# Byte n-gram embedding, three linear-attention layers and top-one expert routing

A Trainium2 kernel in raw Bass, and a series of changes to it. Each change is traced through the code, then its result is given.

Each engine has its own hand-written program, ordered against the others only by semaphores. In the first phase `by_progress` merges the streams of an engine, for each sequence `s` of a pair and half `h` one for the layers and one for embedding and routing (on GpSimd also one for the gathers), by taking the smallest point, which for most points is the running start of the stream plus an offset from the `AT` table; a point below its predecessor is issued directly behind it. Each `(s, h)` works in two of the eight PSUM banks, `bank_a` and `bank_b`, and routes its tokens into one region of `slots` per expert. The second phase loops over four sets `j`: rows arrive in `er[j]`, weights in `ew[2 * j + t]`, the tensor engine runs `turn`, `up` and `down`, ScalarE runs `copy_T` and `relu`, and VectorE runs `normed`, `biased` and `result`. The counts `e_in`, `e_w`, `e_hb`, `e_yp` and `e_ys` order loads, reads and reuse of these buffers.

## The inputs

The reference program's inputs, by name, type and shape:

~~~text
x: int32 [32, 512]
L0_tok_byte_emb: float32 [64, 128]
L0_tok_ngram_emb: float32 [6, 25000, 128]
L0_tok_ngram_gates: float32 [6]
L0_tok_W_enc: float32 [128, 256]
L0_tok_b_enc: float32 [128]
L0_attn_WQ: float32 [3, 4, 128, 32]
L0_attn_WK: float32 [3, 4, 128, 32]
L0_attn_WV: float32 [3, 4, 128, 32]
L0_attn_WG: float32 [3, 128, 128]
L0_attn_WO: float32 [3, 128, 128]
L0_attn_gn_w: float32 [3, 128]
L0_attn_gn_b: float32 [3, 128]
L0_attn_ln1_w: float32 [3, 128]
L0_attn_ln1_b: float32 [3, 128]
L0_attn_ln2_w: float32 [3, 128]
L0_attn_ln2_b: float32 [3, 128]
L0_attn_ffn_w1: float32 [3, 128, 512]
L0_attn_ffn_b1: float32 [3, 512]
L0_attn_ffn_w2: float32 [3, 512, 128]
L0_attn_ffn_b2: float32 [3, 128]
L0_ffn_W1: float32 [8, 128, 256]
L0_ffn_b1: float32 [8, 256]
L0_ffn_W2: float32 [8, 256, 128]
L0_ffn_b2: float32 [8, 128]
L0_ffn_Wg: float32 [128, 8]
L0_ffn_bg: float32 [8]
~~~

## The kernel

This version passes the check below. Parts that the changes do not touch are left out, as marked.

~~~python
from contextlib import ExitStack
import numpy as np
import concourse.bass as bass
from concourse import mybir
F32 = mybir.dt.float32
BF16 = mybir.dt.bfloat16
I32 = mybir.dt.int32
U32 = mybir.dt.uint32
ALU = mybir.AluOpType
ACT = mybir.ActivationFunctionType
AX_X = mybir.AxisListType.X
P = 128
S = 512
CH = S // P
H = 128
HEADS = 4
HD = H // HEADS
LAYERS = 3
FFN = 512
FB = FFN // P
VOCAB = 64
GRAMS = (3, 4, 5, 6, 7, 8)
NG = len(GRAMS)
HASHES = 25000
E = 8
EH = 256
EB = EH // P
DONE = 1 << 20
LATER_GATHERS = (7.05, 12.5, 21.34, 22.17, 59.24, 65.47, 86.1, 94.55, 101.98, 104.91, 113.22, 119.36)
LAGS = ((0.13, 11.99), (28.45, 40.29))
EARLY = ((-15.83, 3.58), (12.53, 32.61))
CLOSING = ((2.51, 3.01), (1.38, 3.83))
AT = {
    "pool rstd1": ((-139.22, 1.25, -0.98), (30.42, 0.23, 2.59)),
    "pool rstd2": ((0.88, 3.18, -0.17), (2.66, -0.51, 1.12)),
    "act norm1_T": ((1.29, 1.52, 2.77), (0.56, 1.08, 1.61)),
    "act v": ((7.66, 6.26, 6.92), (5.21, 4.94, 5.61)),
    "act qkT": ((-16.09, 11.55, 9.1), (9.62, 11.74, 10.73)),
    "act sq": ((18.03, 15.9, 15.93), (17.63, 14.56, 13.21)),
    "act ss1": ((28.36, 25.69, 24.99), (27.65, 28.8, 26.91)),
    "act xn2": ((0.82, 1.45, 1.33), (-109.33, -33.81, -41.77)),
    "act norm2_T": ((-35.85, -42.41, -72.9), (0.78, 0.73, 1.76)),
    "act gelu0": ((5.4, 9.81, 6.31), (6.16, 6.44, 6.42)),
    "act gelu1": ((-134.82, -7.92, -73.48), (-159.26, -94.17, 4.46)),
    "act ss2": ((11.18, 10.89, 95.87), (9.34, 11.76, 29.12)),
    "dve xn1": ((-2.27, 1.45, 0.96), (-2.42, 0.6, 3.33)),
    "dve rope": ((5.9, 7.87, 6.39), (6.56, 6.62, 8.53)),
    "dve sw": ((10.38, -58.69, -49.78), (4.29, 8, -64.65)),
    "dve kv": ((14.11, 12.21, 9.36), (10.93, 11.19, 9.28)),
    "dve mask0": ((16.65, 14.05, 14.9), (16.67, 15.68, 10.8)),
    "dve mask1": ((-1.7, -33.72, -32.34), (-36.06, -32.27, 11.41)),
    "dve ms": ((19.48, 19.3, 20.55), (21.98, 21.81, 20.47)),
    "dve z": ((27.16, 24.15, 22.82), (27.06, 24.88, 22.94)),
    "act spread": ((22.14, 20.49, 22.99), (20.35, 21.05, 19.83)),
    "pe rT_y": ((24.3, 23.2, 23.08), (24.48, 23.38, 22.64)),
    "pool gr": ((24.96, 21.64, 24.88), (24.83, 21.82, 18.14)),
    "pool rstd0": ((51.77,), (57.67,)),
    "pool rstd": ((62.57,), (70.51,)),
    "pool rstd_r": ((16.97,), (7.01,)),
    "dve y1": ((29.04, 29.69, 26.66), (29, 26.27, 26.21)),
    "dve x": ((13.9, 11.06, 16.58), (10.52, 12.38, 13.63)),
    "pe norm1_T": ((2.64, 2.69, 3.1), (1.32, 1.29, 2.19)),
    "pe proj": ((6.17, 5.01, 5.6), (5.91, 4.82, 6.75)),
    "pe qkT": ((9.33, 8.8, 7.51), (8.91, 9.87, 9.3)),
    "pe kv": ((11.45, -17.31, -1.51), (-4.56, -26.85, -12.82)),
    "pe scores": ((16.13, 11.83, 10), (13.06, 13.16, 11.05)),
# ... lines 67 to 93 left out
TILE = 512
TC = TILE // P
SETS = 4
SUB = 256
SC = SUB // P
EPS = 1e-5
ROW = H + 4
NORMS = 2 * LAYERS
OWN = NORMS - 1
APART = 0.35
WIDE = H + 1
LT_COLS = 4 * H + WIDE + FFN + FB * WIDE
EXPERT_COLS = EH + EB * H + EB + H
def columns(widths):
    at, out = 0, {}
    for name, width in widths:
        out[name] = slice(at, at + width)
        at += width
    return out, at
CONST, CONST_COLS = columns([
# ... lines 114 to 117 left out
PARAM, PARAM_COLS = columns([
# ... lines 119 to 121 left out
LW, _ = columns([("qk", 2 * H), ("v", H), ("g", H), ("o", WIDE), ("w1", FFN), ("w2", FB * WIDE)])
EW, _ = columns([("w1", EH), ("w2", EB * H), ("b1", EB), ("b2", H)])
def constants(n_tokens):
# ... lines 125 to 134 left out
    sign = np.tile([-1.0, 1.0], half)
# ... lines 136 to 158 left out
def tower_program(nc, x, gram_table, layer_w, params, consts, expert_w, out):
# ... lines 160 to 168 left out
    slots = nc.dram_tensor("routed_rows", (E * region + TILE, ROW), F32, kind="Internal").ap()
    with ExitStack() as ctx:
        def sb(name, shape, dt=F32):
            return ctx.enter_context(nc.sbuf_tensor(name, shape, dt))
        def sem(name):
            return ctx.enter_context(nc.semaphore(name))
        def two(make, name, *a):
            return [make(f"{name}{s}", *a) for s in range(2)]
        def halves(name):
            return [[sem(f"{name}{st}_{h}") for h in range(2)] for st in range(2)]
# ... lines 179 to 193 left out
        def const(name):
            return con[:, CONST[name]]
        def param(name, k=None, width=1):
            a = par[:, PARAM[name]]
            return a if k is None else a[:, k * width:(k + 1) * width]
# ... lines 199 to 206 left out
        X = two(sb, "X", [P, CH, WIDE + 1])
# ... lines 208 to 220 left out
        V = two(sb, "V", [P, CH, H])
# ... lines 222 to 231 left out
        A = [hid[s][:, :, :, :].rearrange("p h (c x) (y q) -> p h c (x y) q", c=2, q=P) for s in range(2)]
# ... lines 233 to 248 left out
        def lent(buf, at, shape, dt=F32):
            flat_buf = buf[:, :, :] if len(buf.shape) == 3 else buf[:, :, :, :].rearrange("p a c n -> p (a c) n")
            flat_buf = flat_buf.rearrange("p a n -> p (a n)")
            n = int(np.prod(shape))
            v = flat_buf[:, at:at + n]
            v = v if dt == F32 else v.bitcast(dt)
            return v if len(shape) == 1 else v.rearrange("p (a n) -> p a n", a=shape[0])
        GP = NG * P
# ... lines 257 to 280 left out
        psum = ctx.enter_context(nc.psum_tensor("psum", [P, 8, 512], F32))
        def bank(s, k):
            return psum[:, 4 * s + k, :]
        def chunks(ap):
            return ap.rearrange("p (c n) -> p c n", c=CH)
        s_con, s_par, s_lw, s_x = sem("con_loaded"), sem("par_loaded"), sem("lw_loaded"), sem("x_loaded")
# ... lines 287 to 349 left out
        def each_set(name):
            return [sem(f"{name}{j}") for j in range(SETS)]
# ... lines 352 to 363 left out
        def nth(it, per, k):
            return it * per + (k + 1)
        def wait_apart(eng, signal, value, carrier):
            eng.wait_ge(signal, value)
            eng.sem_inc(carrier, 1)
        ATTEND, FEED = 29.8, 14.4
        FIRST, EMBED, ROUTE = 20, 70.6, 62
        def one_by_one(lag, *parts):
            start = lag
            for part, length in parts:
                for point in part:
                    yield start + point
                start += length
        def by_progress(*streams):
            at = [next(stream) for stream in streams]
            while min(at) < DONE:
                n = at.index(min(at))
                at[n] = next(streams[n], DONE)
        def sequences(s, h, attend, feed):
            for it in range(pairs):
                for l in range(LAYERS):
                    yield attend(it, s, l, h), ATTEND
                    yield feed(it, s, l, h), FEED
        def early(part, after=0):
            for point in part:
                yield after + APART * point
        def beside(s, h, embed, route):
            yield early(embed(0, s, h)), FIRST + ROUTE + LAGS[s][h] - EARLY[s][h]
            for it in range(pairs):
                if it + 1 < pairs:
                    yield embed(it + 1, s, h), EMBED
                    yield route(it, s, h), ROUTE if it + 2 < pairs else ROUTE + EMBED
                else:
                    yield early(route(it, s, h), CLOSING[s][h]), 0
        def main_program(embed, attend, feed, route, *others):
            streams = [(s, h, LAGS[s][h]) for s in range(2) for h in range(2)]
            by_progress(*[one_by_one(lag + FIRST, *sequences(s, h, attend, feed)) for s, h, lag in streams],
                        *[one_by_one(EARLY[s][h], *beside(s, h, embed, route)) for s, h, _ in streams],
                        *[one_by_one(EARLY[s][h], *other(s, h)) for s, h, _ in streams for other in others])
        def at(name, h, l=0):
            return AT[name][h][l]
        def pads_done(group):
            groups = range(group % 2, group + 1, 2)
            blocks = sum(4 if g == 0 else 2 - (2 * g + 3 > n_tokens // TILE) for g in groups)
            return 16 * (E * blocks + (group % 2 == 0))
        def half_chunks(h):
            return range(2 * h, 2 * h + 2)
        CS = [slice(2 * h, 2 * h + 2) for h in range(2)]
        TS = [slice(2 * h * P, (2 * h + 2) * P) for h in range(2)]
        def wide(ap):
            return ap[:, 0:2 * WIDE].rearrange("p (c n) -> p c n", n=WIDE)
        def bank_a(s, h):
            return bank(s, 2 * h)
        def bank_b(s, h):
            return bank(s, 2 * h + 1)
        @block.sync
        def _(sp):
            def padded(row):
                return slots[row:row + TILE, :].rearrange("(p c) w -> p c w", p=P)
            def pad_block(block, group):
                for e in range(E):
                    sp.dma_start(padded(e * region + block * TILE), pad[:, :, :]).then_inc(e_pad[group % 2], 16)
            sp.wait_ge(s_p, 1)
            sp.dma_start(xi[0:rows, 0:P], x[0:batches, :].rearrange("b (q t) -> (b q) t", t=P)).then_inc(s_x, 16)
            sp.dma_start(xi[0:rows - 1, P:P + 7],
                         x[0:batches, :].rearrange("b (q t) -> (b q) t", t=P)[1:rows, 0:7]).then_inc(s_x, 16)
            sp.dma_start(con[:, :], consts).then_inc(s_con, 16)
            sp.dma_start(par[:, :], params).then_inc(s_par, 16)
            sp.dma_start(lw[:, :, :], layer_w.rearrange("l p n -> p l n")).then_inc(s_lw, 16)
            for s in range(2):
                sp.dma_start(xb[s][:, :], x[s:s + 1, :].partition_broadcast(P)).then_inc(x_in[s], 16)
            sp.wait_ge(s_hash_f, 5)
            for block in range(4):
                pad_block(block, 0)
            sp.dma_start(padded(E * region), pad[:, :, :]).then_inc(e_pad[0], 16)
            for it in range(1, pairs):
                if it > 1:
                    sp.wait_ge(e_pad[it % 2], pads_done(it - 2))
                for s in range(2):
                    if 2 * it + 2 + s <= n_tokens // TILE:
                        pad_block(2 * it + 2 + s, it)
                    sp.wait_ge(hot[s], nth(it - 1, 2, 1))
                    sp.dma_start(xb[s][:, :], x[it * 2 + s:it * 2 + s + 1, :].partition_broadcast(P))\
                      .then_inc(x_in[s], 16)
            for s in range(2):
                sp.wait_ge(x_in[s], 16 * pairs)
            def load_rows(off, j, t):
                sp.dma_start(er[j][:, SC * t:SC * (t + 1), :],
                             slots[off, :].rearrange("(c p) w -> p c w", p=P)).then_inc(e_in[j], 16)
            def load_weights(ex, j, t):
                sp.dma_start(ew[2 * j + t], expert_w[ex, :, :].rearrange("a p n -> (a p) n")).then_inc(e_w[j], 16)
            def first_weights(j):
                for t in range(2):
                    load_weights(slice(2 * j + t, 2 * j + t + 1), j, t)
            for h in range(2):
                sp.wait_ge(acc_step[1][h], pairs * NG)
            for j in range(2):
                first_weights(j)
            for h in range(2):
                sp.wait_ge(acc_step[0][h], pairs * NG)
            sp.wait_ge(y_p[0], nth(pairs * LAYERS - 1, 2, 1))
            for j in range(2, SETS):
                first_weights(j)
            for s in range(2):
                sp.wait_ge(r_done[s], 16 * CH * pairs)
            for group in (pairs - 2, pairs - 1):
                sp.wait_ge(e_pad[group % 2], pads_done(group))
            for j in range(SETS):
                for t in range(2):
                    e = 2 * j + t
                    load_rows(slice(e * region, e * region + SUB), j, t)
            sp.wait_ge(e_sched, 1)
            def next_rows(it, j):
                sp.wait_ge(e_hb, nth(it, SETS, j))
                for t in range(2):
                    off = sp.value_load(sched[0:1, 0, bass.ds(it * 2 * SETS + (2 * j + t), 1)],
                                        min_val=0, max_val=E * region)
                    load_rows(bass.ds(off, SUB), j, t)
            def next_weights(it, j):
                sp.wait_ge(e_yp, nth(it, SETS, j))
                for t in range(2):
                    ex = sp.value_load(sched[0:1, 1, bass.ds(it * 2 * SETS + (2 * j + t), 1)],
                                       min_val=0, max_val=E - 1)
                    load_weights(bass.ds(ex, 1), j, t)
            with sp.Fori(0, units // SETS) as it:
                next_rows(it, 0)
                for j in range(1, SETS):
                    next_rows(it, j)
                    next_weights(it, j - 1)
                next_weights(it, SETS - 1)
            for j in range(SETS):
                sp.wait_ge(e_in[j], (units // SETS + 1) * 32)
                sp.wait_ge(e_w[j], (units // SETS + 1) * 32)
        @block.gpsimd
        def _(pool):
            pool.memset(xi[:, :], 0).then_inc(s_p, 1)
            r24, r12 = pow(1 << 40, 1, HASHES), pow(1 << 20, 1, HASHES)
            for k, v in enumerate((r24, r12, -HASHES)):
                last = pool.memset(mult_i[:, k:k + 1], v)
            last.then_inc(s_p, 1)
            pool.wait_ge(s_p, 2)
            def times(k):
                return mult_i[:, k:k + 1].to_broadcast([P, NG * P])
            def flat(a):
                return a.rearrange("p g n -> p (g n)")
            pool.wait_ge(s_hash_f, 1)
            pool.tensor_tensor(flat(mod_i[0]), flat(mod_i[0]), times(0), ALU.mult)
            pool.tensor_tensor(flat(mod_i[1]), flat(mod_i[1]), times(1), ALU.mult).then_inc(s_p, 1)
# ... lines 512 to 521 left out
            def link(ins):
                step[0] += 1
                ins.then_inc(s_pool, 1)
                pool.wait_ge(s_pool, step[0])
            def gathered(it, s, h):
                for n in range(2 * NG):
                    yield (1.25 * n - 15, 4.2 * n, LATER_GATHERS[n])[min(it, 2)]
                    if n == 0 and it:
                        pool.wait_ge(acc_step[s][h], it * NG)
                    g, c = n // 2, 2 * h + n % 2
                    at = (it * 2 + s) * CH + c
                    pool.indirect_dma_start(grams[s][:, g, c, :], None, gram_table,
                                            bass.IndirectOffsetOnAxis(ap=idx_all[:, g, at:at + 1], axis=0))\
                        .then_inc(g_done[s][h], 16)
            def gathers(s, h):
                for it in range(pairs):
                    yield gathered(it, s, h), (FIRST + LAGS[s][h] - EARLY[s][h], 72, 3 * (ATTEND + FEED))[min(it, 2)]
            def norm_rstd(it, s, k, h):
                pool.wait_ge(n_ss[s][h], nth(it, OWN, k))
                pool.tensor_tensor(rstd[s][:, CS[h]], ss[s][:, CS[h]], const("half")[:, 0:2], ALU.pow)\
                    .then_inc(n_rstd[s][h], 1)
            def rstd_in_place(ap):
                return pool.tensor_tensor(ap, ap, const("half")[:, 0:2].unsqueeze(2), ALU.pow)
            def embed(it, s, h):
                yield at("pool rstd0", h)
                pool.wait_ge(x0_mom[s], nth(it, 2, h))
                rstd_in_place(side_mom[s][:, CS[h], 1:2]).then_inc(x0_scale[s], 1)
                yield at("pool rstd", h)
                pool.wait_ge(x0_ss[s], nth(it, 2, h))
                pool.tensor_tensor(rstd0[s][:, CS[h]], ss0[s][:, CS[h]], const("half")[:, 0:2], ALU.pow)\
                    .then_inc(x0_r[s], 1)
            def attend(it, s, l, h):
                if l:
                    yield at("pool rstd1", h, l)
                    norm_rstd(it, s, 2 * l - 1, h)
                yield at("pool gr", h, l)
                n = CH * HEADS // 2
                c = slice(h * n, (h + 1) * n)
                pool.wait_ge(y_ms[s], nth(it * LAYERS + l, 2, h))
                pool.tensor_tensor(gr[s][:, c], ms[s][:, c], const("half")[:, 0:n], ALU.pow).then_inc(y_r[s], 1)
            def feed(it, s, l, h):
                yield at("pool rstd2", h, l)
                norm_rstd(it, s, 2 * l, h)
# ... lines 565 to 575 left out
            for s in range(2):
                for h in range(2):
                    pool.wait_ge(g_done[s][h], pairs * (16 * NG * 2))
            with pool.Fori(0, units // SETS) as it:
                for j in range(SETS):
# ... lines 581 to 585 left out
            for j in range(SETS):
                pool.wait_ge(e_out[j], (units // SETS) * (16 * TC))
        @block.scalar
        def _(act):
            act.wait_ge(s_par, 16)
            act.activation(gate[:, :], param("gates"), ACT.Tanh, scale=0.5).then_inc(s_gate_t, 1)
            def embed(it, s, h):
                yield at("act accT", h)
                act.wait_ge(accT_p[s], nth(it, 2, h))
                act.activation(side_T[s][:, TS[h]], bank_b(s, h)[:, 0:2 * P], ACT.Copy).then_inc(accT_s[s], 1)
                yield at("act h0", h)
                act.wait_ge(h0_p[s], nth(it, 2, h))
                act.activation(h0[s][it % 2][:, CS[h], :], chunks(bank_b(s, h))[:, 0:2, :], ACT.Copy).then_inc(h0_s[s], 1)
                yield at("act ss0", h)
                act.wait_ge(x0_s[s], nth(it, 2, h))
                square_sums(ss0, squares0, X0, s, h, x0_ss[s])
            def square_sums(dst, scratch, src, s, h, ready):
                for c in half_chunks(h):
                    last = act.activation(scratch[s][:, c, :], src[s][:, c, 1:], ACT.Square, scale=float(H) ** -0.5,
                                          accum_out=dst[s][:, c:c + 1])
                last.then_inc(ready, 1)
            def norm_apply(s, h, src, scale):
                for c in half_chunks(h):
                    last = act.activation(xn[s][:, c, :], src[s][:, c, 1:WIDE], ACT.Copy, scale=scale[s][:, c:c + 1])
                last.then_inc(n_out[s][h], 1)
            def norm_T(it, s, k, h, src, w, b):
                act.wait_ge(xT_p[s][h], nth(it, NORMS, k))
                act.activation(xT[s][:, TS[h]], src[:, 0:2 * P], ACT.Identity, bias=b, scale=w).then_inc(xT_s[s][h], 1)
            def attend(it, s, l, h):
# ... lines 615 to 628 left out
                yield at("act sq", h, l)
                act.wait_ge(y_p[s], nth(k, 2, h))
                act.activation(sq[s][:, CS[h], :], chunks(bank_a(s, h))[:, 0:2, :], ACT.Square)
                act.activation(zp[s][:, TS[h]], bank_a(s, h)[:, 0:2 * P], ACT.Copy, scale=param("gn_w", l))\
                   .then_inc(y_sq[s], 1)
                yield at("act spread", h, l)
                n = CH * HEADS // 2
                act.wait_ge(y_r[s], nth(k, 2, h))
                act.activation(xn[s][:, CS[h], :].rearrange("p c (n d) -> p (c n) d", d=HD),
                               gr[s][:, h * n:(h + 1) * n].unsqueeze(2).to_broadcast([P, n, HD]), ACT.Copy)\
                   .then_inc(y_rb[s], 1)
                yield at("act ss1", h, l)
                act.wait_ge(y1_s[s], nth(k, 2, h))
                square_sums(ss, squares, Y1, s, h, n_ss[s][h])
            def feed(it, s, l, h):
                k = it * LAYERS + l
                yield at("act xn2", h, l)
                act.wait_ge(n_rstd[s][h], nth(it, OWN, 2 * l))
# ... lines 647 to 649 left out
                for m in range(2):
# ... lines 651 to 656 left out
                    last.then_inc(f_s[s], 1)
                if l < LAYERS - 1:
                    yield at("act ss2", h, l)
                    act.wait_ge(x_s[s], nth(k, 2, h))
                    square_sums(ss, squares, X, s, h, n_ss[s][h])
            def route(it, s, h):
                yield at("act rT", h)
                act.wait_ge(rT_p[s], nth(it, 2, h))
                act.activation(side_T[s][:, TS[h]], bank_b(s, h)[:, 0:2 * P], ACT.Copy).then_inc(rT_s[s], 1)
            main_program(embed, attend, feed, route)
            def copy_T(it, j):
                act.wait_ge(e_T, nth(it, SETS, j))
                act.activation(exT[j][:, :], bank(j % 2, 0), ACT.Copy).then_inc(e_xT, 1)
            def relu(it, j):
                for b in range(EB):
                    act.wait_ge(e_hp, nth(it, SETS * EB, EB * j + b))
                    for t in range(2):
                        c = slice(SUB * t, SUB * (t + 1))
                        last = act.activation(eh[j][:, b, c], bank(j % 2, 1 + b)[:, c], ACT.Relu,
                                              bias=ew[2 * j + t][:, EW["b1"]][:, b:b + 1])
                    last.then_inc(e_hs, 1)
            for j in (0, 1):
                copy_T(0, j)
            with act.Fori(0, units // SETS) as it:
                relu(it, 0)
                copy_T(it, 2)
                relu(it, 1)
                copy_T(it, 3)
                relu(it, 2)
                copy_T(it + 1, 0)
                relu(it, 3)
                copy_T(it + 1, 1)
        @block.vector
        def _(dve):
            step = [0]
            def link(ins):
                step[0] += 1
                ins.then_inc(s_v, 1)
                dve.wait_ge(s_v, step[0])
            dve.wait_ge(s_x, 32)
            link(dve.tensor_copy(xf, xi[:, :]))
            def byte(j):
                return xf[:, j:j + P]
            low = [k for k, n in enumerate(GRAMS) if n < 8]
            for k in low:
                last = dve.tensor_scalar(hv[:, k, :], byte(GRAMS[k] - 1), 256.0 ** (GRAMS[k] - 1), None, ALU.mult)
            for j in range(4):
                last = dve.tensor_scalar(lane[:, j, :], byte(j + 4), 256.0 ** (j + 4), None, ALU.mult)
# ... lines 705 to 719 left out
            def reduce_mod(dst, src):
                link(dve.tensor_scalar(quot_i, src, 1.0 / HASHES, None, ALU.mult))
                link(dve.tensor_copy(quot, quot_i))
                return dve.scalar_tensor_tensor(dst, quot, -float(HASHES), src, ALU.mult, ALU.add)
            for n, shift in enumerate((40, 20)):
                link(dve.tensor_scalar(limb_i, hv, 2.0 ** -shift, None, ALU.mult))
# ... lines 726 to 734 left out
            link(dve.tensor_copy(hv, mod_i[0]))
            link(dve.tensor_scalar(quot, hv, 0.0, float(HASHES), ALU.is_lt, ALU.mult))
            link(dve.tensor_tensor(hv, hv, quot, ALU.add))
            link(dve.tensor_scalar(quot, hv, float(HASHES), -float(HASHES), ALU.is_ge, ALU.mult))
# ... lines 739 to 750 left out
            dve.tensor_copy(idx_all[:, 4:6, 0:rows],
                            psum[:, 1, 0:2 * P].rearrange("p (g n) -> p g n", g=2)[:, :, 0:rows]).then_inc(s_hash_f, 1)
            dve.wait_ge(s_gate_t, 1)
            link(dve.scalar_tensor_tensor(gate[:, :], gate[:, :], 1.0, const("gram_scale"), ALU.add, ALU.mult))
# ... lines 755 to 777 left out
            def centred(w):
                link(dve.tensor_reduce(w[:, :, 0:1], w[:, :, 1:], axis=AX_X, op=ALU.add))
                link(dve.tensor_scalar(w[:, :, 0:1], w[:, :, 0:1], 1.0 / H, None, ALU.mult))
                link(dve.tensor_tensor(w[:, :, 1:], w[:, :, 1:], w[:, :, 0:1].to_broadcast([P, w.shape[1], H]), ALU.subtract))
# ... lines 782 to 811 left out
            def norm_apply(s, h, src, scale):
                dve.tensor_tensor(xn[s][:, CS[h], :], src[s][:, CS[h], 1:WIDE],
                                  scale[s][:, CS[h]].unsqueeze(2).to_broadcast([P, 2, H]), ALU.mult).then_inc(n_out[s][h], 1)
            def side_norm(s, h, src, moments, ready):
                for c in half_chunks(h):
                    last = dve.bn_stats(side_stats[s][:, c, :], src[:, c, :])
                link(last)
                for c in half_chunks(h):
                    last = dve.bn_aggr(moments[:, c, :], side_stats[s][:, c, :])
                link(last)
                dve.tensor_scalar(moments[:, CS[h], 1:2], moments[:, CS[h], 1:2], EPS, None, ALU.add).then_inc(ready, 1)
            def side_norm_apply(s, h, src, moments, dst):
                for c in half_chunks(h):
                    last = dve.tensor_scalar(dst[:, c, :], src[:, c, :], moments[:, c, 0:1], moments[:, c, 1:2],
                                             ALU.subtract, ALU.mult)
                return last
# ... lines 828 to 852 left out
            def attend(it, s, l, h):
                k = it * LAYERS + l
                cs, ts = CS[h], TS[h]
                a, b = bank_a(s, h), bank_b(s, h)
# ... lines 857 to 869 left out
                dve.tensor_tensor(qk[s][:, cs, :], qk[s][:, cs, :], qk2[s][:, h], ALU.add).then_inc(rope[s], 1)
                yield at("dve sw", h, l)
                dve.wait_ge(tg_s[s], nth(k, 2, h))
                dve.scalar_tensor_tensor(sw[s][:, ts], tg[s][:, ts], 1.0, a[:, 2 * P:], ALU.add, ALU.mult)\
                   .then_inc(sw_s[s], 1)
                yield at("dve kv", h, l)
                own = (2, 1)[h]
                dve.wait_ge(kv_p[s], nth(k, 2, h))
                dve.tensor_tensor(kv[s][:, 2 * h:2 * h + own, :], a[:, 0:own * H].rearrange("p (c n) -> p c n", n=H),
                                  const("heads").unsqueeze(1).to_broadcast([P, own, H]), ALU.mult).then_inc(kv_m[s], 1)
                dve.wait_ge(kv_m[s], nth(k, 2, h))
                if h == 1:
                    dve.wait_ge(kv_s[s], nth(k, 2, 0))
                c = h + 1
                dve.tensor_tensor(kv[s][:, c, :], kv[s][:, c - 1, :], kv[s][:, c, :], ALU.add).then_inc(kv_s[s], 1)
                for m in range(2):
                    yield at(f"dve mask{m}", h, l)
                    dve.wait_ge(sc_p[s], nth(k, 4, 2 * h + m))
                    dve.tensor_tensor(A[s][:, h, m], chunks((a, b)[m]), causal.unsqueeze(1).to_broadcast([P, HEADS, P]),
                                      ALU.mult).then_inc(sc_s[s], 1)
                n = CH * HEADS // 2
                yield at("dve ms", h, l)
                dve.wait_ge(ms_p[s], nth(k, 2, h))
                dve.tensor_scalar(ms[s][:, h * n:(h + 1) * n], a[:, 2 * P:2 * P + n], 1.0 / HD, EPS, ALU.mult, ALU.add)\
                   .then_inc(y_ms[s], 1)
                yield at("dve z", h, l)
                dve.wait_ge(rT_y[s], nth(k, 2, h))
                link(dve.tensor_tensor(zp[s][:, ts], a[:, 2 * P:], zp[s][:, ts], ALU.mult))
                dve.scalar_tensor_tensor(zp[s][:, ts], zp[s][:, ts], param("gn_b", l), sw[s][:, ts], ALU.add, ALU.mult)\
                   .then_inc(z_s[s], 1)
                yield at("dve y1", h, l)
                dve.wait_ge(o_p[s], nth(k, 2, h))
                dve.tensor_tensor(Y1[s][:, cs, 0:WIDE], wide(a), (X if l else X0)[s][:, cs, 0:WIDE], ALU.add)\
                   .then_inc(y1_s[s], 1)
            def feed(it, s, l, h):
                k = it * LAYERS + l
                cs = CS[h]
                yield at("dve x", h, l)
                dve.wait_ge(ff_p[s], nth(k, 2, h))
                dve.wait_ge(y1_s[s], nth(k, 2, h))
                dve.tensor_tensor(X[s][:, cs, 0:WIDE], wide(bank_a(s, h)), Y1[s][:, cs, 0:WIDE], ALU.add).then_inc(x_s[s], 1)
            def route(it, s, h):
# ... lines 912 to 914 left out
                if it:
                    dve.wait_ge(r_done[s], it * (16 * CH))
                dve.wait_ge(x_s[s], nth(it * LAYERS + LAYERS - 1, 2, h))
                token = row[s][:, cs, H:H + 1].bitcast(I32)
                dve.tensor_scalar(token, token, float(2 * S), None, ALU.add)
                for c in half_chunks(h):
                    last = dve.scalar_tensor_tensor(row[s][:, c, 0:H], X[s][:, c, 1:WIDE], X[s][:, c, 0:1],
# ... lines 922 to 927 left out
                def each(a):
                    return a.unsqueeze(2).to_broadcast([P, 2, E])
                yield at("dve pick", h)
                dve.wait_ge(r_lg[s], nth(it, 2, h))
                link(dve.tensor_tensor(logit[s][:, cs, :],
                                          bank_b(s, h)[:, 0:2 * E].rearrange("p (c e) -> p c e", e=E),
                                          param("bg").unsqueeze(1).to_broadcast([P, 2, E]), ALU.add))
                link(dve.tensor_reduce(top[s][:, cs], logit[s][:, cs, :], axis=AX_X, op=ALU.max))
                for c in half_chunks(h):
# ... lines 937 to 945 left out
                for c in half_chunks(h):
                    i = c % 2
                    link(dve.tensor_tensor(base[:, c + 1, :], places[:, (2 + i) * E:(3 + i) * E], base[:, c, :], ALU.add))
                link(dve.tensor_tensor(place[s][:, cs, :], places[:, 0:2 * E].rearrange("p (c e) -> p c e", e=E),
                                          base[:, cs, :], ALU.add))
                if h == 1:
                    dve.tensor_copy(base[:, 0, :], base[:, CH, :])
                link(dve.tensor_tensor(place[s][:, cs, :], place[s][:, cs, :], pick_bf[s][:, cs, :], ALU.mult))
                link(dve.tensor_reduce(slot_f[s][:, cs], place[s][:, cs, :], axis=AX_X, op=ALU.add))
                link(dve.tensor_scalar(slot[s][:, cs], slot_f[s][:, cs], 0.0, None, ALU.add))
                dve.tensor_copy(slot_f[s][:, cs], slot[s][:, cs]).then_inc(r_slot[s], 1)
            main_program(embed, attend, feed, route)
            tile_no = con[0:1, CONST["tile"]][:, 0:later]
            link(dve.tensor_tensor(cnt[0:1, 0, :], base[0:1, 0, :], con[0:1, CONST["region"]], ALU.subtract))
            link(dve.tensor_scalar(cnt_i[0:1, 0, :], cnt[0:1, 0, :], -1.0, 0.0, ALU.add, ALU.max))
            link(dve.tensor_scalar(cnt_i[0:1, 0, :], cnt_i[0:1, 0, :], SUB.bit_length() - 1, None,
                                   ALU.logical_shift_right))
            link(dve.tensor_copy(cnt[0:1, 1, :], cnt_i[0:1, 0, :]))
            link(dve.tensor_copy(cum[0:1, 0:1], cnt[0:1, 1, 0:1]))
            for e in range(1, E):
                link(dve.tensor_tensor(cum[0:1, e:e + 1], cum[0:1, e - 1:e], cnt[0:1, 1, e:e + 1], ALU.add))
            link(dve.tensor_tensor(past, cum[0:1, :].unsqueeze(1).to_broadcast([1, later, E]),
                                   tile_no.unsqueeze(2).to_broadcast([1, later, E]), ALU.is_le))
            link(dve.tensor_reduce(tiled[0:1, 0, :], past, axis=AX_X, op=ALU.add))
            link(dve.tensor_tensor(pastn, past,
                                   cnt[0:1, 1, :].unsqueeze(1).to_broadcast([1, later, E]), ALU.mult))
            link(dve.tensor_reduce(tiled[0:1, 1, :], pastn, axis=AX_X, op=ALU.add))
            link(dve.tensor_tensor(tiled[0:1, 2, :], tile_no, tiled[0:1, 1, :], ALU.subtract))
            link(dve.tensor_scalar(tiled[0:1, 2, :], tiled[0:1, 2, :], float(SUB), float(SUB), ALU.mult, ALU.add))
            link(dve.scalar_tensor_tensor(tiled[0:1, 2, :], tiled[0:1, 0, :], float(region), tiled[0:1, 2, :],
                                          ALU.mult, ALU.add))
            link(dve.tensor_scalar(sched[0:1, 0, :], tiled[0:1, 2, :], float(E * region), None, ALU.min))
            dve.tensor_scalar(sched[0:1, 1, :], tiled[0:1, 0, :], float(E - 1), None, ALU.min).then_inc(e_sched, 1)
            def normed(it, j):
                dve.wait_ge(e_in[j], (it + 1) * 32)
                for c in range(TC):
                    last = dve.tensor_scalar(exn[j][:, c, :], er[j][:, c, 0:H], er[j][:, c, H + 1:H + 2],
                                             er[j][:, c, H + 2:H + 3], ALU.subtract, ALU.mult)
                last.then_inc(e_xn, 1)
            def biased(it, j, first=False):
                dve.wait_ge(e_w[j], (it + 1) * 32)
                if not first:
                    dve.wait_ge(e_ys, nth(it - 1, SETS, j + 2))
                for t in range(2):
                    c = slice(SC * t, SC * (t + 1))
                    dve.tensor_tensor(ehb[j][:, c, :], er[j][:, c, 0:H],
                                      ew[2 * j + t][:, EW["b2"]].unsqueeze(1).to_broadcast([P, SC, H]), ALU.add)
                dve.tensor_copy(e_id_in[:, j, :].unsqueeze(2), er[j][:, :, H:H + 1].bitcast(U32)).then_inc(e_hb, 1)
            def result(it, j, first=False):
                dve.wait_ge(e_yp, nth(it, SETS, j))
                dve.wait_ge(e_hb, nth(it, SETS, j))
                if not first:
                    wait_apart(dve, e_out[j], it * (16 * TC), waits_passed)
                dve.tensor_copy(e_id[:, j, :], e_id_in[:, j, :])
                dve.tensor_tensor(ey[j][:, :, :], chunks(bank(j % 2, 3)), ehb[j][:, :, :], ALU.add).then_inc(e_ys, 1)
            def tiles_of(it, first=False):
                for j in range(SETS):
                    if j == 0:
                        normed(it, SETS - 1)
                    else:
                        normed(it + 1, j - 1)
                    result(it, j, first)
                    if j < 2:
                        biased(it, j + 2, first)
                    else:
                        biased(it + 1, j - 2)
            dve.sem_inc(e_ys, 2)
            for j in range(SETS - 1):
                normed(0, j)
            for j in range(2):
                biased(0, j, first=True)
            tiles_of(0, first=True)
            with dve.Fori(1, units // SETS) as it:
                tiles_of(it)
        @block.tensor
        def _(pe):
            def mm(dst, lhsT, rhs, start=True, stop=True):
                return pe.matmul(dst, lhsT, rhs, start=start, stop=stop)
# ... lines 1024 to 1029 left out
            mm(psum[0:VOCAB, 2, 0:H], param("byte_emb"), param("enc_byte"))
            mm(psum[VOCAB:P, 2, 0:H], param("byte_emb"), param("enc_byte")).then_inc(s_hash_T, 1)
            pe.wait_ge(s_hash_f, 5)
            def transposes(dst, src, cs):
                for c in cs:
                    last = pe.transpose(dst[:, c * P:(c + 1) * P], src[:, c, :], eye)
                return last
            def half_transposes(dst, src, h):
                for c in half_chunks(h):
                    last = pe.transpose(dst[:, (c % 2) * P:(c % 2 + 1) * P], src[:, c, :], eye)
                return last
            def norm_T(it, s, k, h, dst):
                pe.wait_ge(n_out[s][h], nth(it, NORMS, k))
                half_transposes(dst, xn[s], h).then_inc(xT_p[s][h], 1)
            def chunk(c):
                return slice(c * P, (c + 1) * P)
            def embed(it, s, h):
                yield at("pe accT", h)
                pe.wait_ge(acc_step[s][h], (it + 1) * NG)
                if it:
                    pe.wait_ge(f_s[s], nth((it - 1) * LAYERS + 1, 4, 2 * h + 1))
                half_transposes(bank_b(s, h), side_n[s], h).then_inc(accT_p[s], 1)
                yield at("pe h0", h)
                pe.wait_ge(accT_s[s], nth(it, 2, h))
                pe.wait_ge(hot[s], nth(it, 2, h))
                if it:
                    pe.wait_ge(sc_s[s], nth((it - 1) * LAYERS + 2, 4, 2 * h + 1))
                for c in half_chunks(h):
                    mm(bank_b(s, h)[:, chunk(c % 2)], side_T[s][:, chunk(c)], param("enc_gram"), c % 2 == 0, False)
# ... lines 1059 to 1062 left out
            def attend(it, s, l, h):
# ... lines 1064 to 1093 left out
                for i in range(2):
                    for r in range(2):
# ... lines 1096 to 1098 left out
                        if i == 1:
                            last.then_inc(sc_p[s], 1)
                yield at("pe values", h, l)
                pe.wait_ge(kv_s[s], nth(k, 2, h))
                pe.wait_ge(sc_s[s], nth(k, 4, 2 * h + 1))
                for c in half_chunks(h):
                    if c:
                        mm(a[:, chunk(c % 2)], kv[s][:, c - 1, :], qkT[s][:, h, 0, c % 2, :], c < 3, False)
                for c in half_chunks(h):
                    i = c % 2
                    for n in range(HEADS):
                        d = slice(n * HD, (n + 1) * HD)
                        last = mm(a[d, chunk(i)], V[s][:, c, d], A[s][:, h, n // 2, 2 * i + n % 2, :], False, i == 1)
                last.then_inc(y_p[s], 1)
                yield at("pe ms", h, l)
                pe.wait_ge(y_sq[s], nth(k, 2, h))
# ... lines 1115 to 1154 left out
            def route(it, s, h):
# ... lines 1156 to 1158 left out
                if it + 1 < pairs:
                    pe.wait_ge(sc_s[s], nth(k, 4, 2 * h + 1))
                half_transposes(b, side_n[s], h).then_inc(rT_p[s], 1)
                yield at("pe logits", h)
# ... lines 1163 to 1170 left out
                if it + 1 < pairs:
                    pe.wait_ge(sc_s[s], nth(k + 1, 4, 2 * h + 1))
                p = pick_bf[s][:, CS[h], :].rearrange("p c e -> p (c e)")
                mm(b[:, 0:2 * E], before_bf[:, :], p)
                mm(b[:, 2 * E:4 * E], ones_bf[:, :], p).then_inc(r_pos[s], 1)
            main_program(embed, attend, feed, route)
            def turn(it, j):
                pe.wait_ge(e_xn, nth(it, SETS, j))
                transposes(bank(j % 2, 0), exn[j], range(TC)).then_inc(e_T, 1)
            def up(it, j):
                pe.wait_ge(e_xT, nth(it, SETS, j))
                pe.wait_ge(e_w[j], (it + 1) * 32)
                for b in range(EB):
                    for t in range(2):
                        c = slice(SUB * t, SUB * (t + 1))
                        last = mm(bank(j % 2, 1 + b)[:, c], ew[2 * j + t][:, EW["w1"]][:, chunk(b)], exT[j][:, c])
                    last.then_inc(e_hp, 1)
            def down(it, j):
                pe.wait_ge(e_hs, nth(it, SETS * EB, EB * j + EB - 1))
                pe.wait_ge(e_ys, nth(it, SETS, j))
                for c in range(TC):
                    for b in range(EB):
                        last = mm(bank(j % 2, 3)[:, chunk(c)], eh[j][:, b, chunk(c)],
                                  ew[2 * j + c // SC][:, EW["w2"]][:, chunk(b)], b == 0, b == EB - 1)
                last.then_inc(e_yp, 1)
            for j in (0, 1):
                turn(0, j)
# ... lines 1198 to 1212 left out
    def t(name):
        return a["L0_attn_" + name]
    def heads(w):
        return w.transpose(0, 2, 1, 3).reshape(LAYERS, H, H)
    def col(v):
        return v.reshape(-1, P).T
    def widened(w):
        return np.concatenate([np.zeros_like(w[..., :1]), w], -1)
    def rep(v):
        return np.broadcast_to(v.reshape(1, -1), (P, v.size))
# ... lines 1223 to 1239 left out
def kernel(**inputs):
# ... lines 1241 to 1245 left out
    args = [nc.dram_tensor(k, v.shape, mybir.dt.from_np(v.dtype), kind="ExternalInput").ap()
            for k, v in arrays.items()]
    out = nc.dram_tensor("out", (batches * S, H), F32, kind="ExternalOutput").ap()
# ... lines 1249 to 1252 left out
~~~

## The check

Each version is built for the chip and then run in the instruction-level simulator with its race detector on. The run must end, and the outputs must be finite and agree with the reference within bounds. A version can fail by a data race (a PSUM bank conflict among them), a semaphore race, a deadlock, NaN or inf, wrong values, a read of memory that it has not written, or a refusal by the build. The simulator fills memory that was never written with NaN and refuses most reads of bytes that still belong to an earlier tile.

## Change 1, to the kernel above

~~~diff
--- before.py
+++ after.py
@@ -47,7 +47,6 @@
     "dve rope": ((5.9, 7.87, 6.39), (6.56, 6.62, 8.53)),
     "dve sw": ((10.38, -58.69, -49.78), (4.29, 8, -64.65)),
     "dve kv": ((14.11, 12.21, 9.36), (10.93, 11.19, 9.28)),
-    "dve mask0": ((16.65, 14.05, 14.9), (16.67, 15.68, 10.8)),
     "dve mask1": ((-1.7, -33.72, -32.34), (-36.06, -32.27, 11.41)),
     "dve ms": ((19.48, 19.3, 20.55), (21.98, 21.81, 20.47)),
     "dve z": ((27.16, 24.15, 22.82), (27.06, 24.88, 22.94)),
@@ -479,18 +478,9 @@
                     off = sp.value_load(sched[0:1, 0, bass.ds(it * 2 * SETS + (2 * j + t), 1)],
                                         min_val=0, max_val=E * region)
                     load_rows(bass.ds(off, SUB), j, t)
-            def next_weights(it, j):
-                sp.wait_ge(e_yp, nth(it, SETS, j))
-                for t in range(2):
-                    ex = sp.value_load(sched[0:1, 1, bass.ds(it * 2 * SETS + (2 * j + t), 1)],
-                                       min_val=0, max_val=E - 1)
-                    load_weights(bass.ds(ex, 1), j, t)
             with sp.Fori(0, units // SETS) as it:
-                next_rows(it, 0)
-                for j in range(1, SETS):
+                for j in range(SETS):
                     next_rows(it, j)
-                    next_weights(it, j - 1)
-                next_weights(it, SETS - 1)
             for j in range(SETS):
                 sp.wait_ge(e_in[j], (units // SETS + 1) * 32)
                 sp.wait_ge(e_w[j], (units // SETS + 1) * 32)
@@ -675,17 +665,30 @@
                         last = act.activation(eh[j][:, b, c], bank(j % 2, 1 + b)[:, c], ACT.Relu,
                                               bias=ew[2 * j + t][:, EW["b1"]][:, b:b + 1])
                     last.then_inc(e_hs, 1)
+            def next_weights(it, j):
+                act.wait_ge(e_hb, nth(it, SETS, j))
+                act.wait_ge(e_yp, nth(it, SETS, j))
+                for t in range(2):
+                    ex = act.value_load(sched[0:1, 1, bass.ds(it * 2 * SETS + (2 * j + t), 1)],
+                                        min_val=0, max_val=E - 1)
+                    act.dma_start(ew[2 * j + t], expert_w[bass.ds(ex, 1), :, :].rearrange("a p n -> (a p) n"))\
+                       .then_inc(e_w[j], 16)
             for j in (0, 1):
                 copy_T(0, j)
+            act.wait_ge(e_sched, 1)
             with act.Fori(0, units // SETS) as it:
                 relu(it, 0)
                 copy_T(it, 2)
                 relu(it, 1)
                 copy_T(it, 3)
+                next_weights(it, 0)
                 relu(it, 2)
                 copy_T(it + 1, 0)
+                next_weights(it, 1)
                 relu(it, 3)
                 copy_T(it + 1, 1)
+                next_weights(it, 2)
+                next_weights(it, 3)
         @block.vector
         def _(dve):
             step = [0]
@@ -882,11 +885,12 @@
                     dve.wait_ge(kv_s[s], nth(k, 2, 0))
                 c = h + 1
                 dve.tensor_tensor(kv[s][:, c, :], kv[s][:, c - 1, :], kv[s][:, c, :], ALU.add).then_inc(kv_s[s], 1)
-                for m in range(2):
-                    yield at(f"dve mask{m}", h, l)
-                    dve.wait_ge(sc_p[s], nth(k, 4, 2 * h + m))
-                    dve.tensor_tensor(A[s][:, h, m], chunks((a, b)[m]), causal.unsqueeze(1).to_broadcast([P, HEADS, P]),
-                                      ALU.mult).then_inc(sc_s[s], 1)
+                yield at("dve mask1", h, l)
+                dve.wait_ge(sc_p[s], nth(k, 4, 2 * h + 1))
+                dve.tensor_tensor(A[s][:, h, :],
+                                  psum[:, 4 * s + 2 * h:4 * s + 2 * h + 2, :].rearrange("p m (n q) -> p m n q", q=P),
+                                  causal.unsqueeze(1).unsqueeze(1).to_broadcast([P, 2, HEADS, P]),
+                                  ALU.mult).then_inc(sc_s[s], 2)
                 n = CH * HEADS // 2
                 yield at("dve ms", h, l)
                 dve.wait_ge(ms_p[s], nth(k, 2, h))
~~~

The reloads of `ew` in the expert loop move from the sync queue to the scalar queue, and the two causal-mask multiplies become one over two PSUM banks, placed at the `dve mask1` points. Two things are to be checked: whether `next_weights` overwrites `ew` only after its last readers finish, and whether every `sc_p` value awaited at those points can arrive without a later VectorE instruction.

`next_weights` awaits `e_hb` and `e_yp` at `nth(it, SETS, j)`. The first follows the `b2` read in `biased`. The second follows `down`, which waits on `relu` through `e_hs`, and `relu` waits on `up` through `e_hp`. Every reader of `ew` is covered.

The layer streams start at `lag + FIRST`: (1, 1) at 60.29, (0, 0) at 20.13. Layer 1 of (0, 0) begins at 20.13 + 29.8 + 14.4 = 64.33. On VectorE, `"dve kv"` of (1, 1), layer 0, is at 71.22. Its mask point is 60.29 - 36.06 = 24.23, the minimum, so the mask is issued directly behind and awaits `sc_p[1]` of 4. The rope add of (0, 0), layer 1, comes later, at 64.33 + 7.87 = 72.20.

On the tensor engine `"pe qkT"` of (0, 0), layer 1, is at 73.13, ahead of `"pe scores"` of (1, 1) at 73.35. It takes the rotated `qk`, so it needs that add's `.then_inc(rope[s], 1)`, the third count of `rope[0]`. The add stands behind the mask, the mask needs the scores, and the scores stand behind `"pe qkT"`. The circle is closed.

Verdict: it deadlocks.

Result: the version deadlocked.

~~~text
DeadlockException: Deadlock detected!
simulate(): machine quiescent with 34 timeline(s) still parked — deadlock:
  core 0 I-12000: parked on SemWait { wait: SyncWait { sync_type: semaphore, id: 183, ant_name: Some("scores_in_psum1"), wait_mode: sem_ge_imm, wait_value: Some(4), wait_reg: None }, receive_overhead_ns: 11 }
  core 0 I-124: parked on SemWait { wait: SyncWait { sync_type: semaphore, id: 118, ant_name: Some("onehot_ready0"), wait_mode: sem_ge_imm, wait_value: Some(4), wait_reg: None }, receive_overhead_ns: 0 }
  core 0 I-21685: parked on DeviceAcquire { device: Engine { engine: PE, component: WAIT_STAGE }, role: OTHER, parts: DeviceParts { mask: 65535, mode: 0 } }
[cut]
~~~

## Change 2, to the kernel above

~~~diff
--- before.py
+++ after.py
@@ -48,7 +48,6 @@
     "dve sw": ((10.38, -58.69, -49.78), (4.29, 8, -64.65)),
     "dve kv": ((14.11, 12.21, 9.36), (10.93, 11.19, 9.28)),
     "dve mask0": ((16.65, 14.05, 14.9), (16.67, 15.68, 10.8)),
-    "dve mask1": ((-1.7, -33.72, -32.34), (-36.06, -32.27, 11.41)),
     "dve ms": ((19.48, 19.3, 20.55), (21.98, 21.81, 20.47)),
     "dve z": ((27.16, 24.15, 22.82), (27.06, 24.88, 22.94)),
     "act spread": ((22.14, 20.49, 22.99), (20.35, 21.05, 19.83)),
@@ -479,18 +478,9 @@
                     off = sp.value_load(sched[0:1, 0, bass.ds(it * 2 * SETS + (2 * j + t), 1)],
                                         min_val=0, max_val=E * region)
                     load_rows(bass.ds(off, SUB), j, t)
-            def next_weights(it, j):
-                sp.wait_ge(e_yp, nth(it, SETS, j))
-                for t in range(2):
-                    ex = sp.value_load(sched[0:1, 1, bass.ds(it * 2 * SETS + (2 * j + t), 1)],
-                                       min_val=0, max_val=E - 1)
-                    load_weights(bass.ds(ex, 1), j, t)
             with sp.Fori(0, units // SETS) as it:
-                next_rows(it, 0)
-                for j in range(1, SETS):
+                for j in range(SETS):
                     next_rows(it, j)
-                    next_weights(it, j - 1)
-                next_weights(it, SETS - 1)
             for j in range(SETS):
                 sp.wait_ge(e_in[j], (units // SETS + 1) * 32)
                 sp.wait_ge(e_w[j], (units // SETS + 1) * 32)
@@ -675,17 +665,30 @@
                         last = act.activation(eh[j][:, b, c], bank(j % 2, 1 + b)[:, c], ACT.Relu,
                                               bias=ew[2 * j + t][:, EW["b1"]][:, b:b + 1])
                     last.then_inc(e_hs, 1)
+            def next_weights(it, j):
+                act.wait_ge(e_hb, nth(it, SETS, j))
+                act.wait_ge(e_yp, nth(it, SETS, j))
+                for t in range(2):
+                    ex = act.value_load(sched[0:1, 1, bass.ds(it * 2 * SETS + (2 * j + t), 1)],
+                                        min_val=0, max_val=E - 1)
+                    act.dma_start(ew[2 * j + t], expert_w[bass.ds(ex, 1), :, :].rearrange("a p n -> (a p) n"))\
+                       .then_inc(e_w[j], 16)
             for j in (0, 1):
                 copy_T(0, j)
+            act.wait_ge(e_sched, 1)
             with act.Fori(0, units // SETS) as it:
                 relu(it, 0)
                 copy_T(it, 2)
                 relu(it, 1)
                 copy_T(it, 3)
+                next_weights(it, 0)
                 relu(it, 2)
                 copy_T(it + 1, 0)
+                next_weights(it, 1)
                 relu(it, 3)
                 copy_T(it + 1, 1)
+                next_weights(it, 2)
+                next_weights(it, 3)
         @block.vector
         def _(dve):
             step = [0]
@@ -882,11 +885,12 @@
                     dve.wait_ge(kv_s[s], nth(k, 2, 0))
                 c = h + 1
                 dve.tensor_tensor(kv[s][:, c, :], kv[s][:, c - 1, :], kv[s][:, c, :], ALU.add).then_inc(kv_s[s], 1)
-                for m in range(2):
-                    yield at(f"dve mask{m}", h, l)
-                    dve.wait_ge(sc_p[s], nth(k, 4, 2 * h + m))
-                    dve.tensor_tensor(A[s][:, h, m], chunks((a, b)[m]), causal.unsqueeze(1).to_broadcast([P, HEADS, P]),
-                                      ALU.mult).then_inc(sc_s[s], 1)
+                yield at("dve mask0", h, l)
+                dve.wait_ge(sc_p[s], nth(k, 4, 2 * h + 1))
+                dve.tensor_tensor(A[s][:, h, :],
+                                  psum[:, 4 * s + 2 * h:4 * s + 2 * h + 2, :].rearrange("p m (n q) -> p m n q", q=P),
+                                  causal.unsqueeze(1).unsqueeze(1).to_broadcast([P, 2, HEADS, P]),
+                                  ALU.mult).then_inc(sc_s[s], 2)
                 n = CH * HEADS // 2
                 yield at("dve ms", h, l)
                 dve.wait_ge(ms_p[s], nth(k, 2, h))
~~~

The reloads of `ew` in the expert loop move from the sync queue to the scalar queue, and the two causal-mask multiplies become one over two PSUM banks, placed at the `dve mask0` points. Two things are to be checked: whether the scalar queue's waits on `e_hb` and `e_yp` can always be met and cover every reader of `ew`, and whether `sc_p` and `sc_s` counts still order `A`.

`biased(it, j)` reads `b2` and raises `e_hb` to 4·it + j + 1. `down(it, j)` raises `e_yp` to that number after `e_hs` from `relu`, which follows `up`. Awaiting both covers all four readers of `ew[2 * j + t]`. Each set's `relu` is queued ahead of its reload, so `down` has its input; `e_ys` for `down(it, 0)` is met by the seed of 2 plus the results through set 2 of the preceding trip. `biased(it + 1, 0)` is the first VectorE wait on a reload of trip `it`, and VectorE issues ahead of it every `biased(it, j)` and the results up to `result(it, 1)`, the last that `down(it, 3)` needs through `e_ys`. `up(it + 1, j)` needs `normed(it + 1, j)`, which VectorE issues behind `result(it, j)` and so behind `down(it, j)`. So no reload's wait feeds itself. Each reload adds 2 × 16 to `e_w[j]`, and `e_sched` is awaited before `value_load`.

The tensor engine raises `sc_p` twice per `k` and `h`, both in the `i == 1` pass. VectorE already awaited the first at `"dve mask0"`; the second follows in that same pass, so 4k + 2h + 2 arrives there. The multiply reads banks 4s + 2h and the next, which are `bank_a` and `bank_b`, and adds 2 to `sc_s`. `"pe values"` awaits `nth(k, 4, 2 * h + 1)`, the total after both banks, before reading `A`.

Verdict: it passes the check.

Result: the version passed the check.

## Change 3, on top of change 2

~~~diff
--- before.py
+++ after.py
@@ -962,7 +962,7 @@
             tile_no = con[0:1, CONST["tile"]][:, 0:later]
             link(dve.tensor_tensor(cnt[0:1, 0, :], base[0:1, 0, :], con[0:1, CONST["region"]], ALU.subtract))
             link(dve.tensor_scalar(cnt_i[0:1, 0, :], cnt[0:1, 0, :], -1.0, 0.0, ALU.add, ALU.max))
-            link(dve.tensor_scalar(cnt_i[0:1, 0, :], cnt_i[0:1, 0, :], SUB.bit_length() - 1, None,
+            link(dve.tensor_scalar(cnt_i[0:1, 0, :], cnt_i[0:1, 0, :], TILE.bit_length() - 1, None,
                                    ALU.logical_shift_right))
             link(dve.tensor_copy(cnt[0:1, 1, :], cnt_i[0:1, 0, :]))
             link(dve.tensor_copy(cum[0:1, 0:1], cnt[0:1, 1, 0:1]))
@@ -975,12 +975,12 @@
                                    cnt[0:1, 1, :].unsqueeze(1).to_broadcast([1, later, E]), ALU.mult))
             link(dve.tensor_reduce(tiled[0:1, 1, :], pastn, axis=AX_X, op=ALU.add))
             link(dve.tensor_tensor(tiled[0:1, 2, :], tile_no, tiled[0:1, 1, :], ALU.subtract))
-            link(dve.tensor_scalar(tiled[0:1, 2, :], tiled[0:1, 2, :], float(SUB), float(SUB), ALU.mult, ALU.add))
+            link(dve.tensor_scalar(tiled[0:1, 2, :], tiled[0:1, 2, :], float(TILE), float(TILE), ALU.mult, ALU.add))
             link(dve.scalar_tensor_tensor(tiled[0:1, 2, :], tiled[0:1, 0, :], float(region), tiled[0:1, 2, :],
                                           ALU.mult, ALU.add))
             link(dve.tensor_scalar(sched[0:1, 0, :], tiled[0:1, 2, :], float(E * region), None, ALU.min))
             dve.tensor_scalar(sched[0:1, 1, :], tiled[0:1, 0, :], float(E - 1), None, ALU.min).then_inc(e_sched, 1)
-            def normed(it, j):
+            def normed(it, j, first=False):
                 dve.wait_ge(e_in[j], (it + 1) * 32)
                 for c in range(TC):
                     last = dve.tensor_scalar(exn[j][:, c, :], er[j][:, c, 0:H], er[j][:, c, H + 1:H + 2],
~~~

The schedule arithmetic behind `sched` uses `TILE` in place of `SUB` for its shift, scale and offset, and `normed` gains an unused `first` parameter. Two things are to be checked: whether the offsets and experts in `sched` visit every routed row once under loads of `SUB` rows, and whether every call of `normed` keeps its wait on `e_in[j]` unchanged.

`TILE.bit_length() - 1` is 9, so an expert with n rows gets (n - 1) >> 9 extra units, at offsets 512·i + 512 from the start of its region, with i an integer. The loads keep their size: first `slice(e * region, e * region + SUB)`, then `load_rows(bass.ds(off, SUB), j, t)`, 256 rows each. Positions 0 to 255, 512 to 767, 1024 to 1279 and so on can be loaded; positions 256 to 511 of every 512 lie in no load.

Take n = 600. The shift gives 599 >> 9 = 1 extra unit, at 512. Rows 0 to 255 and 512 to 599 are visited, and 256 routed rows are skipped. `ey[j]` takes its tokens from `er[j]` alone, so the skipped tokens never get a result, and their rows of `out` keep the simulator's NaN.

The calls `normed(0, j)`, `normed(it, SETS - 1)` and `normed(it + 1, j - 1)` pass two arguments, and the body does not read `first`. The wait `dve.wait_ge(e_in[j], (it + 1) * 32)` is untouched. Every expert holding more than 256 rows loses tokens.

Verdict: it produces NaN or inf.

Result: the version produced NaN or inf.

~~~text
output 0 (32, 512, 128): relative error nan (under 2e-2 is asked for); farthest at (0, 456, 0): nan for -1.980979084968567; 1015296 of 2097152 elements are not finite
~~~
